# Graph network with skip LSTM, gated experts and an adjacency eigenvector

A Trainium2 kernel in raw Bass, and a series of changes to it. Each change is traced through the code, then its result is given.

The vector engine reduces the 64 by 64 adjacency matrix to tridiagonal form, finds one eigenvalue per partition, the column `lam`, by bisection passes, and builds the eigenvectors whose products end up in `UU`, `MIX_U` and `MIX_UT`. The tensor engine serves it by request: each `ask_pe` adds one to `eig_req`, the next `asked()` in program order answers with one or two matmuls, and the last of them adds one to `eig_pe`. Between and after these requests the engines run a first graph layer (`g0`), an LSTM over strided windows, an expert layer (`f0`), a second graph layer (`g1`) and a gated expert layer (`f1`) on 16 tiles of 512 tokens. The eight banks of `PS` are shared by all of these stages, and counting semaphores such as `rows_read`, `mixes_ready` and the `S[...]` family order their reuse. On the vector engine a `Chain` makes each dependent instruction wait for the completion of the one before it.

## The inputs

The reference program's inputs, by name, type and shape:

~~~text
x: float32 [128, 64, 128]
adj: float32 [64, 64]
L0_gnn_Wg0: float32 [128, 128]
L0_gnn_bg0: float32 [128]
L0_gnn_Wg1: float32 [128, 128]
L0_gnn_bg1: float32 [128]
L0_gnn_Wih: float32 [4, 512, 128]
L0_gnn_Whh: float32 [4, 512, 128]
L0_gnn_bih: float32 [4, 512]
L0_gnn_bhh: float32 [4, 512]
L0_ffn_router_w: float32 [32, 128]
L0_ffn_router_b: float32 [32]
L0_ffn_W1: float32 [32, 128, 32]
L0_ffn_b1: float32 [32, 32]
L0_ffn_W2: float32 [32, 32, 128]
L0_ffn_b2: float32 [32, 128]
L1_gnn_W1: float32 [128, 128]
L1_gnn_b1: float32 [128]
L1_gnn_W2: float32 [128, 128]
L1_gnn_b2: float32 [128]
L1_ffn_Wg: float32 [128, 8]
L1_ffn_bg: float32 [8]
L1_ffn_W1: float32 [8, 128, 512]
L1_ffn_b1: float32 [8, 512]
L1_ffn_W2: float32 [8, 512, 128]
L1_ffn_b2: float32 [8, 128]
~~~

## The kernel

This version passes the check below. Parts that the changes do not touch are left out, as marked.

~~~python
from contextlib import ExitStack
import concourse.bass as bass
from concourse import mybir
F32 = mybir.dt.float32
BF16 = mybir.dt.bfloat16
F32R = mybir.dt.float32r
I32 = mybir.dt.int32
ALU = mybir.AluOpType
ACT = mybir.ActivationFunctionType
AX = mybir.AxisListType
P = 128
D = 128
NODES = 64
BATCH = 128
TOK = BATCH * NODES
TILE = 512
NT = TOK // TILE
RING = 4
LAG = 3
GROUP = 4
SKIPS = 4
AFTER = 3
# ... lines 23 to 25 left out
C1 = H1 // P
EPS = 1e-5
SHIFTS = 24
PASSES = 6
PASSES_LSTM = 4
LEAF = 16
SWEEPS = 6
BIG = 2.0 ** 100
class Chain:
    def __init__(self, engine, sem):
        self.engine, self.sem, self.n = engine, sem, 0
    def made(self, ins):
        self.n += 1
        ins.then_inc(self.sem, 1)
        return self.n
    def wait(self, n):
        self.engine.wait_ge(self.sem, n)
    def __call__(self, ins):
        self.wait(self.made(ins))
    def restart(self):
        self.engine.sem_clear(self.sem)
        self.n = 0
def build(nc, xT, adj, adjT, wg, bg0, bg1, wihT, whhT, bih, bhh, rwT, rb, f0w1, f0b1, f0w2, f0b2,
          g1w, g1b1, g1b2, wgate, bgate, f1w1, f1b1, f1w2, f1b2, outT):
    with ExitStack() as ctx:
        def sb(name, shape, dt=F32):
            return ctx.enter_context(nc.sbuf_tensor(name, shape, dt))
        def sem(name):
            return ctx.enter_context(nc.semaphore(name))
        X = sb("X", [P, TOK])
        with ExitStack() as first:
            Hh, WL, W11, W21, W10, W20 = (first.enter_context(nc.sbuf_tensor(name, shape, F32)) for name, shape in (
# ... lines 58 to 63 left out
        NXH, NXL = sb("NXH", [P, GROUP, TILE], F32R), sb("NXL", [P, GROUP, TILE], F32R)
        HIDH, HIDL = sb("HIDH", [P, RING, TILE], F32R), sb("HIDL", [P, RING, TILE], F32R)
        W21L = sb("W21L", [P, E1, C1, D], F32R)
        WG = sb("WG", [P, 2, D])
        BG = sb("BG", [P, 2, D])
        WIH, WHH = WL[:, 0], WL[:, 1]
        BL = sb("BL", [P, 2, SKIPS, 4])
        RW = sb("RW", [P, E0])
        RB = sb("RB", [P, E0])
# ... lines 73 to 77 left out
        WGATE = sb("WGATE", [P, E1])
        BGATE = sb("BGATE", [P, E1])
# ... lines 80 to 93 left out
        MIX_A = sb("MIX_A", [P, P])
        MIX_U = sb("MIX_U", [P, P])
        MIX_UT = sb("MIX_UT", [P, P])
        CX = sb("CX", [P, GROUP, TILE])
        SQ = sb("SQ", [P, GROUP, TILE])
        RS = sb("RS", [P, GROUP, TILE])
        NX = sb("NX", [P, GROUP, TILE])
        PS = ctx.enter_context(nc.psum_tensor("PS", [P, 8, TILE], F32))
        LG = sb("LG", [P, GROUP * 4, E0])
# ... lines 103 to 105 left out
        RSTD = sb("RSTD", [P, GROUP * 4])
        OHT = RS[0:E0, :, :]
# ... lines 108 to 112 left out
        WB, PR = SQ[:, 0:2, :], SQ[:, 2:4, :]
        BLS = sb("BLS", [P, SKIPS, 4])
        GT = (CX, SQ)
        CC, TC, HS = RS[:, 0:2, :], RS[:, 2:4, :], NX[:, 0:2, :]
# ... lines 117 to 119 left out
        ADJ = sb("ADJ", [NODES, NODES])
        ADJT = sb("ADJT", [NODES, NODES])
        mix_zero = sem("mix_zero")
        WLOADS = [
# ... lines 124 to 130 left out
        GLOADS = [(WG[:, :, :], wg), (BG[:, 0, :], bg0.partition_broadcast(P)), (BG[:, 1, :], bg1.partition_broadcast(P))]
        N_LOADS = len(WLOADS)
        G_LOADS = len(GLOADS) + 2
        AQ = sb("AQ", [NODES, 2 * NODES])
        COL = sb("COL", [NODES, 2])
        RHS = sb("RHS", [NODES, NODES + 1])
        ROWS = sb("ROWS", [NODES, NODES + 1])
        sc = sb("sc", [NODES, 24])
        VC = sb("VC", [NODES, 4])
        ROWT = sb("ROWT", [NODES, 3, NODES])
        NE2 = sb("NE2", [NODES, 2, NODES])
        TMP = sb("TMP", [NODES, 2, NODES])
        SCRATCH = sb("SCRATCH", [NODES, 15 * 3 * NODES])
        XB = SCRATCH[:, 0:NODES * SHIFTS].rearrange("p (i k) -> p i k", k=SHIFTS)
        LAM = sb("LAM", [NODES, SHIFTS])
        REC = sb("REC", [NODES, SHIFTS])
        ZZ = sb("ZZ", [NODES, 2, NODES])
        V6 = sb("V6", [NODES, 3, 2])
        AE = sb("AE", [NODES, 3])
        SC3 = sb("SC3", [NODES, 3, 3])
        lf = sb("lf", [NODES, 42, LEAF + 1])
        UU = sb("UU", [NODES, 2, NODES])
# ... lines 153 to 158 left out
        S = {}
        LN = "mean cent sq var sd rec spread norm "
# ... lines 161 to 166 left out
        L = {(p, n): sem(f"lstm{p}_{n}") for p in range(1, SKIPS + 1) for n in ("gate", "act", "fc", "ig", "c", "tc", "h")}
        stored = sem("stored")
        block = ctx.enter_context(nc.Block())
        def tok(t, n=TILE):
            return bass.ds(t * TILE, n)
        def plan(p):
            windows = NODES // p
            batches = {1: 8, 2: 16, 3: 16, 4: 32}[p]
            return windows, batches, BATCH // batches // 2
        def window(p, tile, t):
            windows, batches, _ = plan(p)
            view = Hh[:, bass.ds(tile * (batches * NODES), batches * NODES)].rearrange("q (b n) -> q b n", n=NODES)
            return view[:, :, t:t + (windows - 1) * p + 1:p]
        def wide(x, p):
            windows, batches, _ = plan(p)
            return x[:, 0:windows * batches].rearrange("q (b w) -> q b w", w=windows)
        GATES = (0, 2, 1, 3)
        def first_step(t):
            return 1 + 7 * t // 2
        def tiles_at(i, after):
            return [t for t in range(NT) if i - first_step(t) == after]
        assert first_step(NT - 1) + 7 <= NODES - 3
        @block.sync
        def _(sp):
# ... lines 191 to 201 left out
            for dst, src in WLOADS:
                sp.dma_start(dst, src).then_inc(ld_w, 16)
            sp.wait_ge(mixes_ready, 1)
            for m, (mix, u) in enumerate(((MIX_U, 0), (MIX_UT, 1))):
                for r in range(2):
                    blk = slice(r * NODES, (r + 1) * NODES)
                    sp.dma_start(mix[blk, blk], UU[:, u, :]).then_inc(mixes_ready, 16)
            with sp.Fori(0, NT) as t:
                sp.wait_ge(S["f1", "out"], t + 1)
                sp.dma_start(outT[:, tok(t)], X[:, tok(t)]).then_inc(stored, 16)
            sp.wait_ge(stored, 16 * NT)
        @block.gpsimd
        def _(pool):
# ... lines 215 to 230 left out
            g.drain().then_inc(consts, 1)
            g.nop().then_inc(mix_zero, 1)
            g.memset(ident_b[:, :], 0.0)
            g.memset(neg_sel[:, :, :], -BIG)
# ... lines 235 to 277 left out
            with pool.Fori(0, NT // GROUP) as i:
                for u in range(GROUP):
                    pool.wait_ge(S["f0", "norm"], i * GROUP + u + 1)
                    g.tensor_copy(Hh[:, tok(i * GROUP + u)], NX[:, u, :]).then_inc(S["f0", "kept"], 1)
            g.nop().then_inc(S["f0", "room"], GROUP)
            with pool.Fori(0, NT // GROUP) as i:
                for u in range(GROUP):
                    t = i * GROUP + u
                    pool.wait_ge(S["f0", "relu"], i * GROUP + u + 1)
                    g.tensor_tensor(X[:, tok(t)], X[:, tok(t)], SQ[:, u, :], ALU.add).then_inc(S["f0", "room"], 1)
            pool.wait_ge(S["f0", "room"], GROUP + NT)
            g.nop().then_inc(S["f0", "out"], 1)
            for k, (w, high, low) in enumerate(((W11[:, :, :], W11H[:, :, :], W11L[:, :, :]),
                                                (W21[:, :, :, :], W21H[:, :, :, :], W21L[:, :, :, :]))):
# ... lines 292 to 295 left out
        def _(dve):
            v = nc.vector
            ch = Chain(dve, eig_v)
            dve.wait_ge(consts, 1)
            dve.wait_ge(ld_adj, 32)
            pe_n = [0]
            act_n = [0]
            def ask_pe(ins, step=None):
                pe_n[0] += 1
                ins.then_inc(eig_req, 1)
                if step is not None:
                    gnn_after_reflector(step)
                dve.wait_ge(eig_pe, pe_n[0])
            def root_twice(ins, x, out, tmp, step=None):
                act_n[0] += 1
                ins.then_inc(eig_sq, 1)
                if step is not None:
                    gnn_beside_root(step)
                dve.wait_ge(eig_act, act_n[0])
                ch(v.reciprocal(tmp, out))
                ch(v.scalar_tensor_tensor(out, tmp, x, out, ALU.mult, ALU.add))
            def blocks(x):
                return x.rearrange("p (q d) -> p q d", q=TILE // P)
            def row_bias(row):
                return row.unsqueeze(1).to_broadcast([P, TILE // P, D])
            def done(n, t):
                dve.wait_ge(S["g0", n], t + 1)
            def biased(k, src, bank, dst, t):
                done(src, t)
                v.tensor_tensor(blocks(SQ[:, t % 4, :]), blocks(PS[:, bank, :]), row_bias(BG[:, k, :]), ALU.add)\
                 .then_inc(S["g0", dst], 1)
            def gnn_beside_root(step):
                if step == 0:
                    dve.wait_ge(ld_x, 64)
                    dve.wait_ge(ld_g, 16 * G_LOADS)
                for t in tiles_at(step, 4):
                    biased(0, "y1", 4, "y1s", t)
                for t in tiles_at(step, 6):
                    biased(1, "y2", 6, "y2s", t)
            def gnn_after_reflector(step):
                for t in tiles_at(step, 0):
                    done("mean", t)
                    v.tensor_tensor(CX[:, t % 4, :], X[:, tok(t)], PS[:, 2, :], ALU.subtract).then_inc(S["g0", "cent"], 1)
                for t in tiles_at(step, 2):
                    done("sd", t)
                    cols = slice(4 * (t % 4), 4 * (t % 4) + 4)
                    v.reciprocal(RSTD[:, cols], RSTD[:, cols]).then_inc(S["g0", "rec"], 1)
                for t in tiles_at(step, 3):
                    done("spread", t)
                    v.tensor_tensor(NX[:, t % 4, :], CX[:, t % 4, :], PS[:, 3, :], ALU.mult).then_inc(S["g0", "norm"], 1)
            def s(k):
                return sc[:, k:k + 1]
            def absolute(out, x):
                return v.scalar_tensor_tensor(out, x, -1.0, x, ALU.mult, ALU.max)
            A, QT, I64 = AQ[:, 0:NODES], AQ[:, NODES:], ident[0:NODES, 0:NODES]
# ... lines 351 to 369 left out
            for i in range(NODES - 2):
                ch(v.tensor_tensor(COL[:, 0:1], AQ[:, i:i + 1], below[:, 0, i:i + 1], ALU.mult))
                ask_pe(v.tensor_tensor(RHS[:, NODES:], AQ[:, i:i + 1], below[:, 1, i:i + 1], ALU.mult))
                ch(v.tensor_copy(ROWS[:, :], PS[0:NODES, 0, 0:NODES + 1]))
                al, tail = ROWS[:, i + 1:i + 2], ROWS[:, NODES:]
                v.tensor_scalar(s(10), al, 0.0, 0.5, ALU.is_ge, ALU.subtract)
                root_twice(v.scalar_tensor_tensor(s(8), al, al, tail, ALU.mult, ALU.add),
                           s(8), s(9), s(11), i)
                ch(v.tensor_tensor(s(11), s(9), s(10), ALU.mult))
                v.scalar_tensor_tensor(s(12), al, s(11), s(8), ALU.mult, ALU.add)
                ask_pe(v.scalar_tensor_tensor(VC[:, 0:1], I64[:, i + 1:i + 2], s(11), COL[:, 0:1],
                                              ALU.mult, ALU.add), i)
                v.tensor_scalar(s(12), s(12), 1e-30, None, ALU.max)
                ch(v.tensor_tensor(al, al, s(11), ALU.add))
                ch(v.reciprocal(s(13), s(12)))
                ch(v.scalar_tensor_tensor(s(13), tail, 0.0, s(13), ALU.is_gt, ALU.mult))
                v.tensor_scalar(VC[:, 1:2], VC[:, 0:1], s(13), -1.0, ALU.mult, ALU.mult)
                ch(v.tensor_tensor_reduce(out=TMP[:, 0, :], in0=ROWS[:, 0:NODES], in1=PS[0:NODES, 1, 0:NODES],
                                          scale=1.0, scalar=0.0, op0=ALU.mult, op1=ALU.add, accum_out=s(14)))
                v.scalar_tensor_tensor(AQ[:, :], PS[0:NODES, 1, 0:2 * NODES], VC[:, 1:2], AQ[:, :], ALU.mult, ALU.add)
                ch(v.tensor_tensor(s(15), s(13), s(14), ALU.mult))
                ch(v.scalar_tensor_tensor(s(16), VC[:, 0:1], s(15), PS[0:NODES, 1, 2 * NODES:2 * NODES + 1],
                                          ALU.mult, ALU.subtract))
                ch(v.tensor_tensor(VC[:, 2:3], s(16), s(13), ALU.mult))
                ch(v.scalar_tensor_tensor(A, ROWS[:, 0:NODES], VC[:, 2:3], A, ALU.mult, ALU.add))
            ch(v.tensor_tensor(TMP[:, 0, :], A, I64, ALU.mult))
            ch(v.tensor_tensor(TMP[:, 1, :], A, anti[:, :], ALU.mult))
# ... lines 397 to 400 left out
            ch(v.tensor_copy(ROWT[:, :, :], PS[0:NODES, 0, 0:3 * NODES].rearrange("p (a b) -> p a b", a=3)))
            v.nop().then_inc(rows_read, 1)
            DR, ER, EP = ROWT[:, 0, :], ROWT[:, 1, :], ROWT[:, 2, :]
            ch(v.tensor_tensor(NE2[:, 0, :], EP, EP, ALU.mult))
# ... lines 405 to 415 left out
            def lrow(k, a=0, b=LEAF):
                return lf[:, k, a:b]
            def one(k):
                return lf[:, k, 0:1]
# ... lines 420 to 430 left out
            ch(v.tensor_scalar(s(5), s(5), 2e-3, 0.125, ALU.add, ALU.mult))
            ch(v.reciprocal(one(KAP), s(5)))
            ch(absolute(s(5), ER[:, m1:LEAF]))
            v.tensor_copy(lrow(W1), DR[:, 0:LEAF])
            ch(v.tensor_scalar(lrow(W2, 1), ER[:, 0:m1], one(KAP), None, ALU.mult))
            ch(v.tensor_tensor(lrow(W1, m1), lrow(W1, m1), s(5), ALU.subtract))
            ch(v.tensor_scalar(lrow(DD), lrow(W1), one(KAP), None, ALU.mult))
            ch(v.tensor_tensor(lrow(B, 1), lrow(W2, 1), lrow(W2, 1), ALU.mult))
            def bisect_and_sweep(passes):
                with dve.Fori(0, passes):
                    st = Chain(dve, sturm_v)
                    lc = Chain(dve, leaf_v)
                    st.restart()
                    lc.restart()
                    st(v.tensor_scalar(LAM[:, :], iota_k[:, :], s(3), s(2), ALU.mult, ALU.add))
                    st(v.tensor_tensor(XB, DR.unsqueeze(2).to_broadcast([NODES, NODES, SHIFTS]),
                                       LAM[:, :].unsqueeze(1).to_broadcast([NODES, NODES, SHIFTS]), ALU.subtract))
                    sturm_n = [0]
                    def sturm_step():
                        k = sturm_n[0]
                        sturm_n[0] += 1
                        i = k // 2 + 1
                        if i >= NODES:
                            return
                        if k:
                            dve.wait_ge(sturm_v, st.n)
                        if k % 2 == 0:
                            st.made(v.reciprocal(REC[:, :], XB[:, i - 1, :]))
                        else:
                            st.made(v.scalar_tensor_tensor(XB[:, i, :], REC[:, :], NE2[:, 0, i:i + 1], XB[:, i, :],
                                                           ALU.mult, ALU.add))
                    for _ in range(SWEEPS):
                        lc(v.tensor_scalar(lrow(W3), lrow(DD), one(KAP), None, ALU.add))
                        lc(v.tensor_tensor(lrow(W1, 1), lrow(W3, 1), lrow(W3, 0, m1), ALU.mult))
                        lc(absolute(lrow(W1, 1), lrow(W1, 1)))
                        lc(v.scalar_tensor_tensor(lrow(T1, 1), lrow(W1, 1), 2.0 ** -48, lrow(B, 1), ALU.mult, ALU.is_lt))
                        v.tensor_tensor(lrow(B, 1), lrow(B, 1), lrow(T1, 1), ALU.mult)
                        v.scalar_tensor_tensor(lrow(W2), lrow(T1), 0.0, lrow(IX), ALU.is_equal, ALU.mult)
# ... lines 469 to 498 left out
                        sturm_step()
                        lc.wait(root)
                        root = lc.made(v.scalar_tensor_tensor(one(L13), one(L13), one(L7), one(L5), ALU.mult, ALU.add))
                        sturm_step()
                        lc.wait(root)
                        lc(v.reciprocal(one(L13), one(L13)))
                        lc(v.scalar_tensor_tensor(one(L13), one(L13), one(L4), one(L2), ALU.mult, ALU.subtract))
# ... lines 506 to 548 left out
                        done = lc.made(v.tensor_tensor(lrow(V), lrow(QW), lrow(GA), ALU.subtract))
                        sturm_step()
                        lc.wait(done)
                        v.tensor_tensor(lrow(B, 1), lrow(B, 1), lrow(A1, 1), ALU.add)
                        v.tensor_tensor(lrow(DD), lrow(DD), lrow(V), ALU.subtract)
                        lc(v.tensor_tensor(lrow(W1), lf[:, V, 1:LEAF + 1], lrow(T2), ALU.mult))
                        lc(v.tensor_tensor(lrow(DD), lrow(DD), lrow(W1), ALU.add))
                    dve.wait_ge(sturm_v, st.n)
                    st(v.tensor_scalar(XB, XB, 0.0, None, ALU.is_lt))
                    st(v.tensor_reduce(REC[:, :], XB.rearrange("p i k -> p k i"), AX.X, ALU.add))
                    st(v.tensor_scalar(REC[:, :], REC[:, :], iota_p[:, 0:1], None, ALU.is_le))
                    st(v.tensor_reduce(s(4), REC[:, :], AX.X, ALU.add))
                    st(v.scalar_tensor_tensor(s(2), s(4), s(3), s(2), ALU.mult, ALU.add))
                    st(v.tensor_scalar(s(3), s(3), 1.0 / (SHIFTS + 1), None, ALU.mult))
            def at(st, n, g, u=0, per=1):
                dve.wait_ge(S[st, n], g * (GROUP * per) + u + 1)
            def whole(st, n, g):
                dve.wait_ge(S[st, n], g * GROUP + GROUP)
            def centre(st, g):
                for u in range(GROUP):
                    at(st, "mean", g, u)
                    v.tensor_tensor(CX[:, u, :], X[:, tok(g * GROUP + u)], PS[:, u, :], ALU.subtract)\
                     .then_inc(S[st, "cent"], 1)
            def normalise(st, g):
                dve.wait_ge(S[st, "sd"], g + 1)
                v.reciprocal(RSTD[:, :], RSTD[:, :]).then_inc(S[st, "rec"], 1)
                for u in range(GROUP):
                    at(st, "spread", g, u)
                    v.tensor_tensor(NX[:, u, :], CX[:, u, :], PS[:, 4 + u, :], ALU.mult).then_inc(S[st, "norm"], 1)
            dve.wait_ge(ld_w, 16 * N_LOADS)
            v.tensor_tensor(BLS[:, :, :], BL[:, 0, :, :], BL[:, 1, :, :], ALU.add).then_inc(bl_sum, 1)
            bisect_and_sweep(PASSES_LSTM)
            def first_of(eq, one, width, peak, source, small):
                iota = iota_e[:, 0:width].unsqueeze(1).to_broadcast([P, GROUP * 4, width])
                def spread(x):
                    return x.unsqueeze(2).to_broadcast([P, GROUP * 4, width])
                small(v.tensor_reduce(M16[:, peak, :], source, AX.X, ALU.max))
                small(v.tensor_tensor(eq, source, spread(M16[:, peak, :]), ALU.is_ge))
                small(v.tensor_tensor(eq, eq, iota, ALU.mult))
                small(v.tensor_reduce(M16[:, 5, :], eq, AX.X, ALU.min))
                small(v.tensor_tensor(one, spread(M16[:, 5, :]), iota, ALU.is_equal))
            dve.wait_ge(L[SKIPS, "h"], 2 * SKIPS * plan(SKIPS)[2])
            with dve.Fori(0, NT // GROUP) as g:
# ... lines 592 to 600 left out
                                    RB[:, :].unsqueeze(1).to_broadcast([P, 4, E0]), ALU.add)\
                     .then_inc(S["f0", "lgs"], 1)
                whole("f0", "lgs", g)
                first_of(EQ0[:, :, :], ONE0[:, :, :], E0, 0, LG[:, :, :], Chain(dve, S["f0", "small"]))
                v.nop().then_inc(S["f0", "oh"], 1)
                dve.wait_ge(S["f0", "kept"], g * GROUP + GROUP)
            bisect_and_sweep(PASSES - PASSES_LSTM)
            lam = s(17)
            ch(v.tensor_scalar(s(5), s(3), (SHIFTS + 1) / 2.0, None, ALU.mult))
            ch(v.tensor_tensor(lam, s(2), s(5), ALU.add))
            CUTS = slice(LEAF - 1, 3 * LEAF, LEAF)
            BELOW = slice(LEAF, 3 * LEAF + 1, LEAF)
            def three(k, per=1):
                return SCRATCH[:, k * 3 * NODES:(k + per) * 3 * NODES].rearrange("p (m j) -> p m j", m=3)
            D3, E3, P3, NE3, QQ, RR = three(0), three(1), three(2), three(3, 2), three(5, 2), three(7, 2)
            GM, EQ, CD, CU, ZD, ZU = (three(k) for k in range(9, 15))
            spread3 = [NODES, 3, NODES]
# ... lines 618 to 639 left out
            def ends(t, i):
                return t[:, :, i:2 * NODES - i:last - 2 * i]
# ... lines 642 to 658 left out
            for m in range(3):
                v.tensor_tensor_scan(ZD[:, m, ::-1], CD[:, m, ::-1], EQ[:, m, ::-1], 0.0, ALU.mult, ALU.add)
                last_scan = v.tensor_tensor_scan(ZU[:, m, :], CU[:, m, :], EQ[:, m, :], 0.0, ALU.mult, ALU.add)
            ch(last_scan)
            ch(v.tensor_tensor(ZD, ZD, ZU, ALU.add))
            ch(v.tensor_tensor(ZD, ZD, EQ, ALU.subtract))
            ch(v.tensor_tensor(ZU, ZD, ZD, ALU.mult))
            act_n[0] += 1
            v.tensor_reduce(SC3[:, 0, :], ZU, AX.X, ALU.add).then_inc(eig_sq, 1)
            dve.wait_ge(eig_act, act_n[0])
            ch(v.reciprocal(SC3[:, 2, :], SC3[:, 1, :]))
            ch(v.tensor_tensor(SC3[:, 2, :], SC3[:, 2, :], SC3[:, 0, :], ALU.mult))
            ch(v.tensor_tensor(SC3[:, 1, :], SC3[:, 1, :], SC3[:, 2, :], ALU.add))
            ch(v.reciprocal(SC3[:, 2, :], SC3[:, 1, :]))
            ch(v.tensor_scalar(SC3[:, 2, :], SC3[:, 2, :], 2.0, None, ALU.mult))
            ch(v.tensor_tensor(ZD, ZD, SC3[:, 2, :].unsqueeze(2).to_broadcast(spread3), ALU.mult))
            ask_pe(v.tensor_copy(VC[:, 0:1], lam))
            ch(v.tensor_scalar(TMP[:, 0, :], PS[0:NODES, 0, 0:NODES], 1.0, None, ALU.add))
            ch(absolute(TMP[:, 0, :], TMP[:, 0, :]))
            ch(v.tensor_reduce(s(18), TMP[:, 0, :], AX.X, ALU.max))
            ch(v.tensor_scalar(s(18), s(18), 8.0 * 2.0 ** -24 / 2.0 ** 0.5, None, ALU.mult))
            def cut(c, torn, sign, live):
                ch(v.tensor_scalar(s(6), ER[:, c:c + 1], 0.0, 0.5, ALU.is_ge, ALU.subtract))
                ch(v.tensor_scalar(s(6), s(6), 2.0, None, ALU.mult))
                ch(v.scalar_tensor_tensor(s(7), ZD[:, 0, c + 1:c + 2], s(6), ZD[:, 0, c:c + 1], ALU.mult, ALU.add))
                ch(v.tensor_scalar(sign, s(7), 0.0, 0.5, ALU.is_lt, ALU.subtract))
                ch(absolute(ZU[:, 0, 0:2], ZD[:, torn, c:c + 2]))
                ch(v.tensor_reduce(s(7), ZU[:, 0, 0:2], AX.X, ALU.max))
                ch(v.tensor_tensor(s(7), s(7), ER[:, c:c + 1], ALU.mult))
                ch(absolute(s(7), s(7)))
                ch(v.tensor_tensor(live, s(7), s(18), ALU.is_gt))
# ... lines 690 to 696 left out
            def choose(out, a, b, flag):
                ch(v.tensor_tensor(s(2), a, b, ALU.subtract))
                ch(v.scalar_tensor_tensor(out, s(2), flag, b, ALU.mult, ALU.add))
# ... lines 700 to 707 left out
            ch(v.tensor_copy(UU[:, :, :], PS[0:NODES, 1, 0:2 * NODES].rearrange("p (a b) -> p a b", a=2)))
            v.nop().then_inc(mixes_ready, 1)
            dve.wait_ge(S["f0", "out"], 1)
            with dve.Fori(0, NT // GROUP) as g:
# ... lines 712 to 729 left out
            def spread(x):
                return x.unsqueeze(2).to_broadcast([P, GROUP * 4, E1])
            def by_tile(x):
                return x.rearrange("p (u q) e -> p u q e", u=GROUP)
            def part(k):
                return GW3[:, :, :, k:3 * E1:3].rearrange("p q u e -> p u q e")
            GATE = (
# ... lines 737 to 751 left out
            DEVIATION = (
# ... lines 753 to 761 left out
            WEIGHTS = (
# ... lines 763 to 773 left out
            def prepare(k, n, banks=(3, 3, 3, 3)):
                if k == 0:
                    small.restart()
                for u in range(GROUP):
# ... lines 778 to 781 left out
                    if k == 51 + 5 * u:
                        at("f1", "spread", n, u)
                        v.tensor_tensor(CX[:, u, :], CX[:, u, :], PS[:, banks[u], :], ALU.mult).then_inc(S["f1", "norm"], 1)
                    if k == (100, 104, 108, 129)[u]:
                        at("f1", "nxh", n, u)
# ... lines 787 to 792 left out
                if k == 48:
                    v.reciprocal(RSTD[:, :], root).then_inc(S["f1", "rec"], 1)
                if k == 70:
                    dve.wait_ge(S["f1", "lg"], n + 1)
# ... lines 797 to 810 left out
            CHUNKS = GROUP * E1 * C1
            def main(g, n):
                for k in range(CHUNKS + LAG):
# ... lines 814 to 828 left out
                    if n is not None:
                        prepare(k, n)
            dve.wait_ge(S["g1", "out"], NT)
            dve.wait_ge(S["f1", "split"], 4)
            v.nop().then_inc(S["f1", "prod"], 2)
            for k in range(CHUNKS + 2):
                prepare(k, 0, (3, 4, 5, 6))
# ... lines 836 to 839 left out
        def _(act):
            a = nc.scalar.activation
            for n in range(1 + NODES - 2):
                act.wait_ge(eig_sq, n + 1)
                x, out = (sc[:, 3:4], sc[:, 4:5]) if n == 0 else (sc[:, 8:9], sc[:, 9:10])
                a(out, x, ACT.Sqrt, bias=eps_c[0:NODES, 1:2]).then_inc(eig_act, 1)
                for t in tiles_at(n - 1, 1):
                    act.wait_ge(S["g0", "cent"], t + 1)
# ... lines 848 to 858 left out
            def at(st, n, g, u=0, per=1):
                act.wait_ge(S[st, n], g * (GROUP * per) + u + 1)
            def squares(st, g):
                for u in range(GROUP):
                    at(st, "cent", g, u)
                    a(SQ[:, u, :], CX[:, u, :], ACT.Square).then_inc(S[st, "sq"], 1)
            def deviations(st, g):
                at(st, "var", g, GROUP - 1)
                a(RSTD[:, :], PS[:, 4, 0:GROUP * 4], ACT.Sqrt, bias=eps_c[:, 0:1]).then_inc(S[st, "sd"], 1)
            act.wait_ge(bl_sum, 1)
            for p in range(1, SKIPS + 1):
# ... lines 870 to 890 left out
            with act.Fori(0, NT // GROUP) as g:
                squares("f0", g)
                deviations("f0", g)
                for u in range(GROUP):
                    at("f0", "ohT", g, u)
                    a(NOT0[:, tok(g * GROUP + u)], PS[0:E0, 4 + u, :], ACT.Copy, scale=-1.0, bias=1.0)\
                        .then_inc(S["f0", "nots"], 1)
            nc.scalar.nop().then_inc(S["f0", "bank"], GROUP)
            act.wait_ge(S["f0", "nots"], NT)
            with act.Fori(0, NT // GROUP) as g:
                for u in range(GROUP):
                    a(OHT[:, u, :], NOT0[:, tok(g * GROUP + u)], ACT.Copy, scale=-1.0, bias=1.0)\
                        .then_inc(S["f0", "flags"], 1)
                for k in range(GROUP * C0 + AFTER):
# ... lines 905 to 910 left out
                    if k >= C0 + AFTER - 1 and (k - AFTER + 1) % C0 == 0:
                        u = (k - AFTER + 1) // C0 - 1
                        at("f0", "fin", g, u)
                        at("f0", "room", g, u)
                        a(SQ[:, u, :], PS[:, 4 + u, :], ACT.Relu).then_inc(S["f0", "relu"], 1)
                        at("f0", "relu", g, u)
                        nc.scalar.nop().then_inc(S["f0", "bank"], 1)
            act.wait_ge(eig_sq, NODES)
            a(SC3[:, 1, :], SC3[:, 0, :], ACT.Sqrt).then_inc(eig_act, 1)
            with act.Fori(0, NT // GROUP) as g:
                squares("g1", g)
                deviations("g1", g)
                for u in range(GROUP):
                    at("g1", "m1", g, u)
                    a(RS[:, u, :], PS[:, 4 + u, :], ACT.Relu, bias=G1B1[:, 0:1]).then_inc(S["g1", "g"], 1)
            CHUNKS = GROUP * E1 * C1
# ... lines 927 to 962 left out
        def _(pe):
# ... lines 964 to 967 left out
            def asked():
                requests[0] += 1
                pe.wait_ge(eig_req, requests[0])
            def variance(out, squares):
                for q in range(TILE // P):
                    last = mm(out[:, q:q + 1], squares[:, q * P:(q + 1) * P], mean_w[:, 0:1], start=True, stop=True)
                return last
            def spread(out, u):
                for q in range(TILE // P):
                    b = 4 * u + q
                    last = mm(out[:, q * P:(q + 1) * P], RSTD[:, b:b + 1].broadcast_to([P, P]), ident[:, :],
                              start=True, stop=True)
                return last
            def used(n, t):
                if t:
                    pe.wait_ge(S["g0", n], t)
            def made(n, t):
                pe.wait_ge(S["g0", n], t + 1)
            def by_blocks(bank, src, weight, t, n):
                for q in range(TILE // P):
                    last = mm(PS[:, bank, q * P:(q + 1) * P], src[:, t % 4, q * P:(q + 1) * P], weight, start=True, stop=True)
                last.then_inc(S["g0", n], 1)
            def gnn_after_column(step):
                for t in tiles_at(step, 0):
                    used("sd", t)
                    mm(PS[:, 2, :], mean_w[:, :], X[:, tok(t)], start=True, stop=True).then_inc(S["g0", "mean"], 1)
                for t in tiles_at(step, 3):
                    made("rec", t)
                    used("norm", t)
                    spread(PS[:, 3, :], t % 4).then_inc(S["g0", "spread"], 1)
                for t in tiles_at(step, 5):
                    made("y1s", t)
                    used("g", t)
                    by_blocks(5, SQ, MIX_A[:, :], t, "m1")
            def gnn_after_reflector(step):
                for t in tiles_at(step, 1):
                    made("sq", t)
                    variance(PS[:, 2, 0:4], SQ[:, t % 4, :]).then_inc(S["g0", "var"], 1)
                for t in tiles_at(step, 3):
                    made("norm", t)
                    used("y1s", t)
                    by_blocks(4, NX, WG[:, 0, :], t, "y1")
                for t in tiles_at(step, 5):
                    made("g", t)
                    used("y2s", t)
                    by_blocks(6, RS, WG[:, 1, :], t, "y2")
                for t in tiles_at(step, 6):
                    made("y2s", t)
                    used("out", t)
                    by_blocks(7, SQ, MIX_A[:, :], t, "m2")
            asked()
            mm(PS[0:NODES, 0, 0:NODES], ones[0:NODES, 0:NODES], TMP[:, 1, :], start=True, stop=True).then_inc(eig_pe, 1)
            for i in range(NODES - 2):
                asked()
                mm(PS[0:NODES, 0, 0:NODES + 1], COL[:, 0:1].broadcast_to(sq), RHS[:, :], start=True, stop=True)\
                    .then_inc(eig_pe, 1)
                if i == 0:
                    pe.wait_ge(ld_x, 64)
# ... lines 1026 to 1028 left out
                mm(PS[0:NODES, 1, 0:2 * NODES], VC[:, 0:1].broadcast_to(sq), AQ[:, :], start=True, stop=True)
                mm(PS[0:NODES, 1, 2 * NODES:2 * NODES + 1], A, VC[:, 0:1], start=True, stop=True).then_inc(eig_pe, 1)
                gnn_after_reflector(i)
            asked()
            mm(PS[0:NODES, 0, 0:3 * NODES], ones[0:NODES, 0:NODES], ROWT[:, :, :], start=True, stop=True)\
                .then_inc(eig_pe, 1)
            def at(st, n, g, u=0, per=1):
                pe.wait_ge(S[st, n], g * (GROUP * per) + u + 1)
            def moments(st, g):
                for u in range(GROUP):
                    mm(PS[:, u, :], mean_w[:, :], X[:, tok(g * GROUP + u)], start=True, stop=True)\
                        .then_inc(S[st, "mean"], 1)
                for u in range(GROUP):
                    at(st, "sq", g, u)
                    variance(PS[:, 4, 4 * u:4 * u + 4], SQ[:, u, :]).then_inc(S[st, "var"], 1)
                pe.wait_ge(S[st, "rec"], g + 1)
                for u in range(GROUP):
                    spread(PS[:, 4 + u, :], u).then_inc(S[st, "spread"], 1)
            def by_tokens(st, g, src, ready, weight, bank, made):
                for u in range(GROUP):
                    at(st, ready, g, u)
                    for q in range(TILE // P):
                        last = mm(PS[:, bank + u, q * P:(q + 1) * P], src[:, u, q * P:(q + 1) * P], weight,
                                  start=True, stop=True)
                    last.then_inc(S[st, made], 1)
            def gnn(st, weights, mixes):
                with pe.Fori(0, NT // GROUP) as g:
                    moments(st, g)
                    by_tokens(st, g, NX, "norm", weights[:, 0, :], 0, "y1")
                    by_tokens(st, g, SQ, "y1s", mixes[0][:, :], 4, "m1")
                    by_tokens(st, g, RS, "g", weights[:, 1, :], 0, "y2")
                    by_tokens(st, g, SQ, "y2s", mixes[1][:, :], 4, "m2")
                    at(st, "out", g, GROUP - 1)
            pe.wait_ge(rows_read, 1)
            pe.wait_ge(S["g0", "out"], NT)
            pe.wait_ge(ld_w, 16 * N_LOADS)
            for p in range(1, SKIPS + 1):
# ... lines 1066 to 1068 left out
                with pe.Fori(0, pairs) as i:
                    for t in range(p):
                        for u in range(2):
# ... lines 1072 to 1075 left out
                            for k in gates:
                                ins = mm(wide(PS[:, 4 * u + k, :], p), WIH[:, p - 1, k, :], window(p, i * 2 + u, t),
                                         start=True, stop=(t == 0))
                                if t == 0:
                                    ins.then_inc(L[p, "gate"], 1)
                            if t:
                                pe.wait_ge(L[p, "h"], n - 1)
# ... lines 1083 to 1087 left out
            with pe.Fori(0, NT // GROUP) as g:
# ... lines 1089 to 1098 left out
                    for q in range(TILE // P):
                        last = mm(PS[0:E0, 4 + u, q * P:(q + 1) * P], ONE0[:, 4 * u + q, :], ident[:, :],
                                  start=True, stop=True)
                    last.then_inc(S["f0", "ohT"], 1)
                pe.wait_ge(S["f0", "nots"], g * GROUP + GROUP)
            pe.wait_ge(S["f0", "kept"], NT)
            with pe.Fori(0, NT // GROUP) as g:
                LAG = 2
                for k in range(GROUP * C0 + LAG):
                    if k < GROUP * C0:
                        u, c = k // C0, k % C0
                        if k >= 4:
                            at("f0", "act", g, k - 4, C0)
# ... lines 1112 to 1120 left out
                        mm(PS[:, 4 + u, :], W20[:, c, :], CX[:, j % 4, :], start=(c == 0), stop=False)\
                            .then_inc(S["f0", "o"], 1)
                        if c == C0 - 1:
                            at("f0", "flags", g, u)
                            mm(PS[:, 4 + u, :], B20[:, :], OHT[:, u, :], start=False, stop=True)\
                                .then_inc(S["f0", "fin"], 1)
            pe.wait_ge(S["f0", "bank"], GROUP + NT)
            asked()
            mm(PS[0:NODES, 0, 0:NODES], VC[:, 0:1].broadcast_to(sq), I64, start=True, stop=True).then_inc(eig_pe, 1)
            asked()
            mm(PS[0:NODES, 0, 0:NODES], ZZ[:, 0, :], I64, start=True, stop=True).then_inc(eig_pe, 1)
            asked()
            mm(PS[0:NODES, 1, 0:NODES], QT, ZZ[:, 1, :], start=True, stop=True)
            mm(PS[0:NODES, 1, NODES:2 * NODES], ZZ[:, 1, :], QT, start=True, stop=True).then_inc(eig_pe, 1)
            pe.wait_ge(S["f0", "out"], 1)
            pe.wait_ge(mixes_ready, 1 + 4 * 16)
            gnn("g1", G1W, (MIX_U, MIX_UT))
            CHUNKS = GROUP * E1 * C1
            def product(out, wh, wl, xh, xl, start, stop):
                mm(out, wh, xh, start=start, stop=False)
                mm(out, wl, xh, start=False, stop=False)
                return mm(out, wh, xl, start=False, stop=stop)
# ... lines 1143 to 1205 left out
def kernel(x, adj, L0_gnn_Wg0, L0_gnn_bg0, L0_gnn_Wg1, L0_gnn_bg1, L0_gnn_Wih, L0_gnn_Whh, L0_gnn_bih, L0_gnn_bhh,
# ... lines 1207 to 1211 left out
    def n(a):
        return np.asarray(a)
    def lstm_w(w):
        return n(w).transpose(2, 0, 1).reshape(D, SKIPS, 4, D)
    def lstm_b(b):
        return n(b).reshape(SKIPS, 4, D).transpose(2, 0, 1)
# ... lines 1218 to 1232 left out
    args = [nc.dram_tensor(k, a.shape, mybir.dt.from_np(a.dtype), kind="ExternalInput").ap()
            for k, a in arrays.items()]
    args.append(nc.dram_tensor("outT", (D, TOK), F32, kind="ExternalOutput").ap())
# ... lines 1236 to 1239 left out
~~~

## The check

Each version is built for the chip and then run in the instruction-level simulator with its race detector on. The run must end, and the outputs must be finite and agree with the reference within bounds. A version can fail by a data race (a PSUM bank conflict among them), a semaphore race, a deadlock, NaN or inf, wrong values, a read of memory that it has not written, or a refusal by the build. The simulator fills memory that was never written with NaN and refuses most reads of bytes that still belong to an earlier tile.

## Change 1, to the kernel above

This one passes the check and is taken as given; a later change starts from it.

~~~diff
--- before.py
+++ after.py
@@ -29,7 +29,7 @@
 PASSES = 6
 PASSES_LSTM = 4
 LEAF = 16
-SWEEPS = 6
+SWEEPS_LSTM, SWEEPS_FFN = 6, 5
 BIG = 2.0 ** 100
 class Chain:
     def __init__(self, engine, sem):
@@ -436,7 +436,7 @@
             ch(v.tensor_tensor(lrow(W1, m1), lrow(W1, m1), s(5), ALU.subtract))
             ch(v.tensor_scalar(lrow(DD), lrow(W1), one(KAP), None, ALU.mult))
             ch(v.tensor_tensor(lrow(B, 1), lrow(W2, 1), lrow(W2, 1), ALU.mult))
-            def bisect_and_sweep(passes):
+            def bisect_and_sweep(passes, sweeps):
                 with dve.Fori(0, passes):
                     st = Chain(dve, sturm_v)
                     lc = Chain(dve, leaf_v)
@@ -459,7 +459,7 @@
                         else:
                             st.made(v.scalar_tensor_tensor(XB[:, i, :], REC[:, :], NE2[:, 0, i:i + 1], XB[:, i, :],
                                                            ALU.mult, ALU.add))
-                    for _ in range(SWEEPS):
+                    for _ in range(sweeps):
                         lc(v.tensor_scalar(lrow(W3), lrow(DD), one(KAP), None, ALU.add))
                         lc(v.tensor_tensor(lrow(W1, 1), lrow(W3, 1), lrow(W3, 0, m1), ALU.mult))
                         lc(absolute(lrow(W1, 1), lrow(W1, 1)))
@@ -553,6 +553,8 @@
                         v.tensor_tensor(lrow(DD), lrow(DD), lrow(V), ALU.subtract)
                         lc(v.tensor_tensor(lrow(W1), lf[:, V, 1:LEAF + 1], lrow(T2), ALU.mult))
                         lc(v.tensor_tensor(lrow(DD), lrow(DD), lrow(W1), ALU.add))
+                    while sturm_n[0] < 2 * (NODES - 1):
+                        sturm_step()
                     dve.wait_ge(sturm_v, st.n)
                     st(v.tensor_scalar(XB, XB, 0.0, None, ALU.is_lt))
                     st(v.tensor_reduce(REC[:, :], XB.rearrange("p i k -> p k i"), AX.X, ALU.add))
@@ -577,7 +579,7 @@
                     v.tensor_tensor(NX[:, u, :], CX[:, u, :], PS[:, 4 + u, :], ALU.mult).then_inc(S[st, "norm"], 1)
             dve.wait_ge(ld_w, 16 * N_LOADS)
             v.tensor_tensor(BLS[:, :, :], BL[:, 0, :, :], BL[:, 1, :, :], ALU.add).then_inc(bl_sum, 1)
-            bisect_and_sweep(PASSES_LSTM)
+            bisect_and_sweep(PASSES_LSTM, SWEEPS_LSTM)
             def first_of(eq, one, width, peak, source, small):
                 iota = iota_e[:, 0:width].unsqueeze(1).to_broadcast([P, GROUP * 4, width])
                 def spread(x):
@@ -604,10 +606,16 @@
                 first_of(EQ0[:, :, :], ONE0[:, :, :], E0, 0, LG[:, :, :], Chain(dve, S["f0", "small"]))
                 v.nop().then_inc(S["f0", "oh"], 1)
                 dve.wait_ge(S["f0", "kept"], g * GROUP + GROUP)
-            bisect_and_sweep(PASSES - PASSES_LSTM)
+            bisect_and_sweep(PASSES - PASSES_LSTM, SWEEPS_FFN)
             lam = s(17)
             ch(v.tensor_scalar(s(5), s(3), (SHIFTS + 1) / 2.0, None, ALU.mult))
             ch(v.tensor_tensor(lam, s(2), s(5), ALU.add))
+            ask_pe(v.tensor_copy(VC[:, 0:1], lam))
+            ch(v.tensor_scalar(TMP[:, 0, :], PS[0:NODES, 0, 0:NODES], 1.0, None, ALU.add))
+            v.nop().then_inc(rows_read, 1)
+            ch(absolute(TMP[:, 0, :], TMP[:, 0, :]))
+            ch(v.tensor_reduce(s(18), TMP[:, 0, :], AX.X, ALU.max))
+            ch(v.tensor_scalar(s(18), s(18), 8.0 * 2.0 ** -24 / 2.0 ** 0.5, None, ALU.mult))
             CUTS = slice(LEAF - 1, 3 * LEAF, LEAF)
             BELOW = slice(LEAF, 3 * LEAF + 1, LEAF)
             def three(k, per=1):
@@ -663,20 +671,17 @@
             ch(v.tensor_tensor(ZD, ZD, ZU, ALU.add))
             ch(v.tensor_tensor(ZD, ZD, EQ, ALU.subtract))
             ch(v.tensor_tensor(ZU, ZD, ZD, ALU.mult))
-            act_n[0] += 1
-            v.tensor_reduce(SC3[:, 0, :], ZU, AX.X, ALU.add).then_inc(eig_sq, 1)
-            dve.wait_ge(eig_act, act_n[0])
-            ch(v.reciprocal(SC3[:, 2, :], SC3[:, 1, :]))
-            ch(v.tensor_tensor(SC3[:, 2, :], SC3[:, 2, :], SC3[:, 0, :], ALU.mult))
-            ch(v.tensor_tensor(SC3[:, 1, :], SC3[:, 1, :], SC3[:, 2, :], ALU.add))
-            ch(v.reciprocal(SC3[:, 2, :], SC3[:, 1, :]))
-            ch(v.tensor_scalar(SC3[:, 2, :], SC3[:, 2, :], 2.0, None, ALU.mult))
+            norm, root, quotient = (SC3[:, k, :] for k in range(3))
+            ch(v.tensor_reduce(norm, ZU, AX.X, ALU.add))
+            ch(v.tensor_scalar(root.bitcast(I32), norm.bitcast(I32), 0.5, float(0x1fbd1df5), ALU.mult, ALU.add))
+            ch(v.reciprocal(quotient, root))
+            ch(v.tensor_tensor(quotient, quotient, norm, ALU.mult))
+            ch(v.tensor_tensor(root, root, quotient, ALU.add))
+            ch(v.reciprocal(quotient, root))
+            ch(v.tensor_tensor(quotient, quotient, norm, ALU.mult))
+            ch(v.scalar_tensor_tensor(root, root, 0.25, quotient, ALU.mult, ALU.add))
+            ch(v.reciprocal(quotient, root))
             ch(v.tensor_tensor(ZD, ZD, SC3[:, 2, :].unsqueeze(2).to_broadcast(spread3), ALU.mult))
-            ask_pe(v.tensor_copy(VC[:, 0:1], lam))
-            ch(v.tensor_scalar(TMP[:, 0, :], PS[0:NODES, 0, 0:NODES], 1.0, None, ALU.add))
-            ch(absolute(TMP[:, 0, :], TMP[:, 0, :]))
-            ch(v.tensor_reduce(s(18), TMP[:, 0, :], AX.X, ALU.max))
-            ch(v.tensor_scalar(s(18), s(18), 8.0 * 2.0 ** -24 / 2.0 ** 0.5, None, ALU.mult))
             def cut(c, torn, sign, live):
                 ch(v.tensor_scalar(s(6), ER[:, c:c + 1], 0.0, 0.5, ALU.is_ge, ALU.subtract))
                 ch(v.tensor_scalar(s(6), s(6), 2.0, None, ALU.mult))
@@ -915,8 +920,6 @@
                         a(SQ[:, u, :], PS[:, 4 + u, :], ACT.Relu).then_inc(S["f0", "relu"], 1)
                         at("f0", "relu", g, u)
                         nc.scalar.nop().then_inc(S["f0", "bank"], 1)
-            act.wait_ge(eig_sq, NODES)
-            a(SC3[:, 1, :], SC3[:, 0, :], ACT.Sqrt).then_inc(eig_act, 1)
             with act.Fori(0, NT // GROUP) as g:
                 squares("g1", g)
                 deviations("g1", g)
~~~

## Change 2, on top of change 1

~~~diff
--- before.py
+++ after.py
@@ -1105,7 +1105,7 @@
                     last.then_inc(S["f0", "ohT"], 1)
                 pe.wait_ge(S["f0", "nots"], g * GROUP + GROUP)
             pe.wait_ge(S["f0", "kept"], NT)
-            with pe.Fori(0, NT // GROUP) as g:
+            def experts(g):
                 LAG = 2
                 for k in range(GROUP * C0 + LAG):
                     if k < GROUP * C0:
@@ -1127,9 +1127,13 @@
                             at("f0", "flags", g, u)
                             mm(PS[:, 4 + u, :], B20[:, :], OHT[:, u, :], start=False, stop=True)\
                                 .then_inc(S["f0", "fin"], 1)
-            pe.wait_ge(S["f0", "bank"], GROUP + NT)
+            with pe.Fori(0, NT // GROUP - 1) as g:
+                experts(g)
             asked()
             mm(PS[0:NODES, 0, 0:NODES], VC[:, 0:1].broadcast_to(sq), I64, start=True, stop=True).then_inc(eig_pe, 1)
+            pe.wait_ge(rows_read, 2)
+            experts(NT // GROUP - 1)
+            pe.wait_ge(S["f0", "bank"], GROUP + NT)
             asked()
             mm(PS[0:NODES, 0, 0:NODES], ZZ[:, 0, :], I64, start=True, stop=True).then_inc(eig_pe, 1)
             asked()
~~~

This change takes the last group of the expert loop out of the tensor engine's `Fori` and puts the `lam` matmul before it. Two things are to be checked: whether every ScalarE read of `PS` bank 0 from the preceding groups has finished when the `lam` matmul writes it, and whether `rows_read` reaches 2 only after the vector engine has read that result.

The expert outputs accumulate in `PS[:, 4 + u, :]`, banks 4 to 7, and hidden chunks rotate with period four, as `at("f0", "act", g, k - 4, C0)` shows. With `LAG = 2` a group ends only after the product of chunk `GROUP * C0 - 1`, and the last four products read all four slots `CX[:, j % 4, :]`, the activated chunks. Those operands exist only once ScalarE has read the hidden banks. Matmuls run in program order, so the `lam` matmul follows the last product of group 2. The Relu reads of ScalarE that can still be open touch banks 4 to 7, so bank 0 is free.

`rows_read` gets its first count after the `ROWT` copy. The second is the nop behind `ch(v.tensor_scalar(TMP[:, 0, :], PS[0:NODES, 0, 0:NODES], ...))`, and `ch` holds the vector engine until that read has completed. The value 2 therefore means that bank 0 was read, and `experts(3)` may reuse it.

The vector engine needs nothing from group 3 to make its request. Groups 3 + 1 still yield `NT` = 16 `bank` counts, which with the `GROUP` that ScalarE's nop adds before its expert loop make `GROUP + NT` = 20.

Verdict: it passes the check.

Result: the version passed the check.

## Change 3, on top of change 2

~~~diff
--- before.py
+++ after.py
@@ -1058,6 +1058,7 @@
                 with pe.Fori(0, NT // GROUP) as g:
                     moments(st, g)
                     by_tokens(st, g, NX, "norm", weights[:, 0, :], 0, "y1")
+                    pe.wait_ge(mixes_ready, 1 + 4 * 16)
                     by_tokens(st, g, SQ, "y1s", mixes[0][:, :], 4, "m1")
                     by_tokens(st, g, RS, "g", weights[:, 1, :], 0, "y2")
                     by_tokens(st, g, SQ, "y2s", mixes[1][:, :], 4, "m2")
@@ -1140,7 +1141,6 @@
             mm(PS[0:NODES, 1, 0:NODES], QT, ZZ[:, 1, :], start=True, stop=True)
             mm(PS[0:NODES, 1, NODES:2 * NODES], ZZ[:, 1, :], QT, start=True, stop=True).then_inc(eig_pe, 1)
             pe.wait_ge(S["f0", "out"], 1)
-            pe.wait_ge(mixes_ready, 1 + 4 * 16)
             gnn("g1", G1W, (MIX_U, MIX_UT))
             CHUNKS = GROUP * E1 * C1
             def product(out, wh, wl, xh, xl, start, stop):
~~~

This change moves the tensor engine's wait for `mixes_ready` from before `gnn` to a point inside its loop, after the `y1` products. Two things are to be checked: whether the copy of `PS` bank 1 into `UU` is complete before `moments` writes that bank, and whether all four DMAs into `MIX_U` and `MIX_UT` have landed before a matmul reads them.

The product that feeds `UU` is written to `PS` bank 1 by two matmuls, the second carrying the 129th `eig_pe` count. The vector engine waits for that count and then reads bank 1, partitions 0 to 63, in `ch(v.tensor_copy(UU[:, :, :], PS[0:NODES, 1, ...]))`; its nop raises `mixes_ready` to 1 afterwards. On the tensor engine the next wait is now only `pe.wait_ge(S["f0", "out"], 1)`. GpSimd gives that count after 20 `room` counts, and it says nothing about the copy. `moments` then issues `mm(PS[:, u, :], mean_w[:, :], ...)`, and u = 1 writes bank 1 on all 128 partitions. The tensor engine is ordered after the vector engine's last request, which precedes the copy. Write and read of bank 1 are unordered, in the same quadrants.

The four DMAs add 16 each, so `1 + 4 * 16` = 65 needs all of them complete. The moved wait stands before `m1` and `m2`, the readers of `MIX_U` and `MIX_UT`, so these hold. It stands after `moments` in the same trip, however, and leaves the bank 1 access unprotected.

Verdict: it fails with a data race.

Result: the version failed with a data race.

~~~text
PsumBankConflict: PSUM bank conflict (core 0): PE WRITE(PS) and the earlier DVE READ(PS) both use PSUM bank 1, partitions 0-31, and nothing orders them: the earlier instruction is DVE instruction #6078 and engine PE is only synchronized with DVE instructions through #6077. Two engines may not access one 2048-byte PSUM bank within the same 32-partition quadrant at the same time, reads included and whether or not their bytes overlap (here partitions 0-63 on DVE and 0-127 on PE): the bank is one single-ported RAM per partition and the hardware does not arbitrate. On trn2 the NEFF runs to completion and NRT reports TRAINIUM_NC_ERROR_TYPE_PSUM_COLLISION (NRT_EXEC_COMPLETED_WITH_ERR, code 1004), a colliding read can return corrupted data and a colliding Activation or DVE write is mostly dropped; measured for every pairing of a PE write, an Activation read or write and a DVE read or write in one block, clean across quadrants and across banks. Order the two with a semaphore wait, or put them on different banks. (neuron-cc's scheduler fences such pairs, in a pass concourse does not run; Tile serializes the accesses to each PSUM bank.)
[cut]
~~~

## Change 4, on top of change 2

~~~diff
--- before.py
+++ after.py
@@ -610,12 +610,6 @@
             lam = s(17)
             ch(v.tensor_scalar(s(5), s(3), (SHIFTS + 1) / 2.0, None, ALU.mult))
             ch(v.tensor_tensor(lam, s(2), s(5), ALU.add))
-            ask_pe(v.tensor_copy(VC[:, 0:1], lam))
-            ch(v.tensor_scalar(TMP[:, 0, :], PS[0:NODES, 0, 0:NODES], 1.0, None, ALU.add))
-            v.nop().then_inc(rows_read, 1)
-            ch(absolute(TMP[:, 0, :], TMP[:, 0, :]))
-            ch(v.tensor_reduce(s(18), TMP[:, 0, :], AX.X, ALU.max))
-            ch(v.tensor_scalar(s(18), s(18), 8.0 * 2.0 ** -24 / 2.0 ** 0.5, None, ALU.mult))
             CUTS = slice(LEAF - 1, 3 * LEAF, LEAF)
             BELOW = slice(LEAF, 3 * LEAF + 1, LEAF)
             def three(k, per=1):
~~~

This change removes the vector engine's request for the `lam` product, the computation of `s(18)` from it, and the `rows_read` increment beside it. Two things are to be checked: whether `rows_read` still reaches the 2 that the tensor engine waits for, and whether each remaining `eig_req` increment is answered by the `asked()` whose matmul the vector engine expects.

`rows_read` gets one count after the `ROWT` copy, and the removed nop was the increment that brought it to 2. The tensor engine still has `pe.wait_ge(rows_read, 2)` after its `lam` matmul, so it would stop there with the last expert group undone.

The requests shift as well. The `lam` `asked()` takes the next request, which was meant for `ZZ[:, 0, :]`, and multiplies an old `VC[:, 0:1]`. The request after that finds the tensor engine held at `rows_read`.

The third matter is `s(18)`. The deleted `v.tensor_reduce(s(18), TMP[:, 0, :], AX.X, ALU.max)` and the scaling behind it are its writers, while `cut` keeps `ch(v.tensor_tensor(live, s(7), s(18), ALU.is_gt))`. `cut` runs on the vector engine's own chain and waits for no other engine. The comparison prepares the vectors that the remaining requests announce, and the first of those would still be answered by the `lam` matmul. The stuck wait therefore does not stop the vector engine before the comparison, which reads a column of `sc` that was never written.

Verdict: it reads memory that it has not written, or goes out of bounds.

Result: the version read memory that it had not written, or went out of bounds.

~~~text
RuntimeError: Attempt to read data for sbuf tensor sc (id: 68) accessed memory that's uninitialized
~~~

## Change 5, on top of change 2

~~~diff
--- before.py
+++ after.py
@@ -1058,6 +1058,7 @@
                 with pe.Fori(0, NT // GROUP) as g:
                     moments(st, g)
                     by_tokens(st, g, NX, "norm", weights[:, 0, :], 0, "y1")
+                    pe.wait_ge(mixes_ready, 1 + 4 * 16)
                     by_tokens(st, g, SQ, "y1s", mixes[0][:, :], 4, "m1")
                     by_tokens(st, g, RS, "g", weights[:, 1, :], 0, "y2")
                     by_tokens(st, g, SQ, "y2s", mixes[1][:, :], 4, "m2")
@@ -1140,7 +1141,7 @@
             mm(PS[0:NODES, 1, 0:NODES], QT, ZZ[:, 1, :], start=True, stop=True)
             mm(PS[0:NODES, 1, NODES:2 * NODES], ZZ[:, 1, :], QT, start=True, stop=True).then_inc(eig_pe, 1)
             pe.wait_ge(S["f0", "out"], 1)
-            pe.wait_ge(mixes_ready, 1 + 4 * 16)
+            pe.wait_ge(mixes_ready, 1)
             gnn("g1", G1W, (MIX_U, MIX_UT))
             CHUNKS = GROUP * E1 * C1
             def product(out, wh, wl, xh, xl, start, stop):
~~~

This change lowers the tensor engine's `mixes_ready` wait before `gnn` to 1 and puts the full wait inside the loop, before the `m1` products. Two things are to be checked: whether `mixes_ready` at 1 guarantees that `PS` bank 1 has been copied to `UU` before `moments` overwrites it, and whether every read of `MIX_U` and `MIX_UT` follows the full count.

`mixes_ready` starts at 0 and its first increment is the vector engine's nop after `ch(v.tensor_copy(UU[:, :, :], PS[0:NODES, 1, ...]))`. `ch` waits for the copy's completion before that nop is issued. The sync engine's DMAs cannot raise the count earlier, because `sp.wait_ge(mixes_ready, 1)` stands in front of them. A value of 1 therefore means that bank 1 has been read. `pe.wait_ge(mixes_ready, 1)` precedes `gnn`, so the `moments` matmul with u = 1 writes bank 1 after the copy.

Two mixes times two blocks make four DMAs of 16, so `1 + 4 * 16` = 65 is the sum of the nop and four full completions. The Trainium skill, page "DMA: Bandwidth & Descriptors", states that only a DMA's full 16 means that its data has landed; 65 cannot be reached with any of the four short. The new wait stands before `m1`, which reads `MIX_U`, and before `m2`, which reads `MIX_UT`. What runs ahead of it, `moments` and `y1`, uses `mean_w`, `X`, `SQ`, `RSTD`, `ident`, `NX` and `G1W`. In later trips the count is still 65, so the wait passes.

Verdict: it passes the check.

Result: the version passed the check.

## Change 6, on top of change 2

~~~diff
--- before.py
+++ after.py
@@ -1140,7 +1140,7 @@
             mm(PS[0:NODES, 1, 0:NODES], QT, ZZ[:, 1, :], start=True, stop=True)
             mm(PS[0:NODES, 1, NODES:2 * NODES], ZZ[:, 1, :], QT, start=True, stop=True).then_inc(eig_pe, 1)
             pe.wait_ge(S["f0", "out"], 1)
-            pe.wait_ge(mixes_ready, 1 + 4 * 16)
+            pe.wait_ge(mixes_ready, 1)
             gnn("g1", G1W, (MIX_U, MIX_UT))
             CHUNKS = GROUP * E1 * C1
             def product(out, wh, wl, xh, xl, start, stop):
~~~

This change lowers the count of `mixes_ready` that the tensor engine waits for before `gnn` from `1 + 4 * 16` to 1. Two things are to be checked: whether the copy from `PS` bank 1 into `UU` is complete before `moments` writes that bank, and whether the DMAs into `MIX_U` and `MIX_UT` have landed before the `m1` and `m2` products read them.

The copy `ch(v.tensor_copy(UU[:, :, :], PS[0:NODES, 1, ...]))` completes before the vector engine issues the nop that gives `mixes_ready` its first count, and the sync engine waits for that count before it starts any DMA into `MIX_U` or `MIX_UT`. A value of 1 therefore proves that bank 1 has been read, and the `moments` write to bank 1 with u = 1 is ordered behind the copy. The first place holds.

The four DMAs into the blocks of `MIX_U` and `MIX_UT` are issued by the sync engine after the same value 1, and each adds 16: the count rises to 65 when all have landed. The tensor engine now leaves its wait at 1, the very event that lets these DMAs begin. Inside `gnn` the `m1` products wait for `y1s`, which comes from the vector engine's copy into `SQ` and carries no news of the DMAs. `by_tokens(st, g, SQ, "y1s", mixes[0][:, :], 4, "m1")` reads `MIX_U` with no wait above 1 behind it. The DMA write and the matmul read are unordered, and the same is true of `MIX_UT` in `m2`.

Verdict: it fails with a data race.

Result: the version failed with a data race.

~~~text
RaceCondition: Single-core race (core 0)
READ(MIX_U) without proper synchronization with prior op WRITE(MIX_U) that updates mixes_ready to 17, but this READ only waited on mixes_ready >= 1. The prior op is SDMA packets on HWDGE queue of SP (qSPDynamicHW) engines 0,1,2,3,4,5,6,7,8,9,10,11,12,13,14,15 (#30 on engine 0).
Prior Instruction I-84 :  SP DMACopy wait:S[mixes_ready]>=1 out=[dt.float32@MIX_U_set:[[128, 64], [1, 64]]] in=[dt.float32@UU_set:[[128, 64], [1, 64]]] queue=qSPDynamicHW mode=Copy oob_is_err=True cce_op=AluOpType.bypass single_packet=False ant_dge_precooked=False  update:S[mixes_ready]+=16
[cut]
~~~

## Change 7, on top of change 2

~~~diff
--- before.py
+++ after.py
@@ -300,11 +300,9 @@
             dve.wait_ge(ld_adj, 32)
             pe_n = [0]
             act_n = [0]
-            def ask_pe(ins, step=None):
+            def ask_pe(ins):
                 pe_n[0] += 1
                 ins.then_inc(eig_req, 1)
-                if step is not None:
-                    gnn_after_reflector(step)
                 dve.wait_ge(eig_pe, pe_n[0])
             def root_twice(ins, x, out, tmp, step=None):
                 act_n[0] += 1
@@ -377,13 +375,16 @@
                            s(8), s(9), s(11), i)
                 ch(v.tensor_tensor(s(11), s(9), s(10), ALU.mult))
                 v.scalar_tensor_tensor(s(12), al, s(11), s(8), ALU.mult, ALU.add)
-                ask_pe(v.scalar_tensor_tensor(VC[:, 0:1], I64[:, i + 1:i + 2], s(11), COL[:, 0:1],
-                                              ALU.mult, ALU.add), i)
-                v.tensor_scalar(s(12), s(12), 1e-30, None, ALU.max)
+                v.scalar_tensor_tensor(VC[:, 0:1], I64[:, i + 1:i + 2], s(11), COL[:, 0:1], ALU.mult, ALU.add)\
+                 .then_inc(eig_req, 1)
+                pe_n[0] += 1
                 ch(v.tensor_tensor(al, al, s(11), ALU.add))
+                ch(v.tensor_scalar(s(12), s(12), 1e-30, None, ALU.max))
                 ch(v.reciprocal(s(13), s(12)))
                 ch(v.scalar_tensor_tensor(s(13), tail, 0.0, s(13), ALU.is_gt, ALU.mult))
                 v.tensor_scalar(VC[:, 1:2], VC[:, 0:1], s(13), -1.0, ALU.mult, ALU.mult)
+                gnn_after_reflector(i)
+                dve.wait_ge(eig_pe, pe_n[0])
                 ch(v.tensor_tensor_reduce(out=TMP[:, 0, :], in0=ROWS[:, 0:NODES], in1=PS[0:NODES, 1, 0:NODES],
                                           scale=1.0, scalar=0.0, op0=ALU.mult, op1=ALU.add, accum_out=s(14)))
                 v.scalar_tensor_tensor(AQ[:, :], PS[0:NODES, 1, 0:2 * NODES], VC[:, 1:2], AQ[:, :], ALU.mult, ALU.add)
@@ -1058,6 +1059,7 @@
                 with pe.Fori(0, NT // GROUP) as g:
                     moments(st, g)
                     by_tokens(st, g, NX, "norm", weights[:, 0, :], 0, "y1")
+                    pe.wait_ge(mixes_ready, 1 + 4 * 16)
                     by_tokens(st, g, SQ, "y1s", mixes[0][:, :], 4, "m1")
                     by_tokens(st, g, RS, "g", weights[:, 1, :], 0, "y2")
                     by_tokens(st, g, SQ, "y2s", mixes[1][:, :], 4, "m2")
@@ -1140,7 +1142,7 @@
             mm(PS[0:NODES, 1, 0:NODES], QT, ZZ[:, 1, :], start=True, stop=True)
             mm(PS[0:NODES, 1, NODES:2 * NODES], ZZ[:, 1, :], QT, start=True, stop=True).then_inc(eig_pe, 1)
             pe.wait_ge(S["f0", "out"], 1)
-            pe.wait_ge(mixes_ready, 1 + 4 * 16)
+            pe.wait_ge(mixes_ready, 1)
             gnn("g1", G1W, (MIX_U, MIX_UT))
             CHUNKS = GROUP * E1 * C1
             def product(out, wh, wl, xh, xl, start, stop):
~~~

This change does the reflector's scalar work before the `eig_pe` wait, with the `s(12)` clamp after the `al` update, and splits the `mixes_ready` wait in two. Two things are to be checked: whether each access to `s(12)` is ordered after the write it depends on, and whether `PS` bank 1 has been copied to `UU` before `moments` overwrites it.

`s(12)` is written by `v.scalar_tensor_tensor(s(12), al, s(11), s(8), ...)` without a chain wait. Behind it come the `VC[:, 0:1]` write that carries `eig_req`, then `ch(v.tensor_tensor(al, al, s(11), ALU.add))`. That `ch` waits on the completion of the `al` update, the third in a strictly first-in, first-out queue, and the Trainium skill, page "VectorE: DVE Perf Modes", names the semaphore as one cure for a stale same-engine read after a write. The clamp reads `s(12)` after this wait. The clamp is itself in `ch`, so `v.reciprocal(s(13), s(12))` follows its completion.

The `eig_pe` wait still precedes the first read of `PS` bank 1 and the `AQ` update. `gnn_after_reflector(i)` keeps its place between request and wait, and `pe_n[0]` still rises by one per request.

After the eigenvector product, the `UU` copy stands in `ch`, and the nop behind it gives `mixes_ready` its first count; the DMAs wait for that count. `pe.wait_ge(mixes_ready, 1)` thus puts `moments` after the copy of bank 1. The wait for 65 stands before `m1` and `m2`, the readers of `MIX_U` and `MIX_UT`.

Verdict: it passes the check.

Result: the version passed the check.
